# A change to a kernel

A Trainium2 kernel in raw Bass. Each change is traced through the code before it is run; then its result is given, and at the end why.

## The inputs

From the reference program:

~~~python
kernel_name = 'mk_lm_tower_d2_tok_ids768_r4_8aaa90'
~~~

The reference program's inputs, by name, type and shape:

~~~text
x: int32 [8, 512]
L0_tok_wte: float32 [50257, 192]
L0_tok_W_proj: float32 [512, 192]
L0_tok_ln_w: float32 [192]
L0_tok_ln_b: float32 [192]
L0_tok_W_val: float32 [512, 192]
L0_tok_W_out: float32 [192, 512]
L0_tok_trace0: float32 [8, 64, 64]
L0_attn_W_qkv: float32 [192, 576]
L0_attn_W_proj: float32 [192, 192]
L0_attn_b_proj: float32 [192]
L0_attn_proj_mat: float32 [44, 16]
L0_ffn_phi: float32 [192, 64, 1]
L0_ffn_scale: float32 [1]
L0_ffn_w1: float32 [64, 192, 768]
L0_ffn_b1: float32 [64, 768]
L0_ffn_w2: float32 [64, 768, 192]
L0_ffn_b2: float32 [64, 192]
L1_attn_w_qkv: float32 [192, 576]
L1_attn_b_qkv: float32 [576]
L1_attn_w_proj: float32 [192, 192]
L1_attn_b_proj: float32 [192]
L1_ffn_ln1_g: float32 [192]
L1_ffn_ln1_b: float32 [192]
L1_ffn_qkv_w: float32 [192, 576]
L1_ffn_qkv_b: float32 [576]
L1_ffn_proj_w: float32 [192, 192]
L1_ffn_proj_b: float32 [192]
L1_ffn_ln2_g: float32 [192]
L1_ffn_ln2_b: float32 [192]
L1_ffn_gate_w: float32 [192, 8]
L1_ffn_w1: float32 [8, 192, 768]
L1_ffn_b1: float32 [8, 768]
L1_ffn_w2: float32 [8, 768, 192]
L1_ffn_b2: float32 [8, 192]
~~~

## The kernel

This version passes the check below. Parts that the changes do not touch are left out, as marked.

~~~python
import concourse.bass as bass
from concourse import mybir
F32 = mybir.dt.float32
BF16 = mybir.dt.bfloat16
I32 = mybir.dt.int32
U32 = mybir.dt.uint32
ALU = mybir.AluOpType
ACT = mybir.ActivationFunctionType
AX = mybir.AxisListType
RED = bass.bass_isa.ReduceOp
P = 128
B, S, D = 8, 512, 192
T = S // P
NT = B * T
# ... lines 15 to 17 left out
NH, HD = 12, 16
NG, HG = 3, 4
NF = 44
NE, HID = 64, 768
NX = 8
KH = HID // P
# ... lines 24 to 26 left out
TR = 2 * P
NTILE = NT + NX - 1
# ... lines 29 to 32 left out
B2_AT = B1_AT + KH + 2
ROUTED = B2_AT + D
HEAD = 4
RW = HEAD + D
SLOT = 4 * (2 * HID + KH * D)
GE, RING = 4, 3
EXPERT = HID + HH + KH * D
H_AT, X_AT, C_AT = 0, 24576, 49152
R_AT = C_AT + 6144
E_AT = R_AT + 8 * SLOT
# ... lines 43 to 45 left out
        self.arena, self.at, self.end = arena, at, end
# ... lines 47 to 65 left out
class Link:
    def __init__(self, eng, sem, base=0):
        self.eng, self.sem, self.base, self.n = eng, sem, base, 0
    def __call__(self, ins):
        self.n += 1
        ins.then_inc(self.sem, 1)
        self.eng.wait_ge(self.sem, self.base + self.n)
# ... lines 73 to 87 left out
        with nc.Block(no_gpsimd_drain=True) as block:
            @block.gpsimd
            def _(pool):
                for a, b in runs:
                    pool.sem_clear(range(a, b))
# ... lines 93 to 98 left out
        self.sem, self.per, self.credit = SEMS.new(nc, name), per, credit
# ... lines 100 to 102 left out
    def wait(self, eng, b, k):
        eng.wait_ge(self.sem, b * self.per + (k + self.credit))
# ... lines 105 to 109 left out
    link(v.scalar_tensor_tensor(out=work, in0=dm, scalar=h / 2.0, in1=dm, op0=ALU.mult, op1=ALU.mult))
# ... lines 111 to 115 left out
    m.arena_t = nc.alloc_sbuf_tensor("arena", [P, END // 4], F32)
    m.arena = m.arena_t.ap()
    m.ps = nc.alloc_psum_tensor("ps", [P, 8, 512], F32).ap()
    c = Cut(m.arena, C_AT, R_AT)
    m.H = Cut(m.arena, H_AT, X_AT)(P, [B, T, D])
# ... lines 121 to 125 left out
    m.rstd = c(P, [B, T])
# ... lines 127 to 129 left out
    m.one = c(P, [1])
# ... lines 131 to 138 left out
def embed_and_trace(nc, m, io):
# ... lines 140 to 153 left out
    ps = m.ps
    sem = lambda name: SEMS.new(nc, name)
# ... lines 156 to 161 left out
    s_cp, s_c, s_y, s_yc, s_u, s_uc, s_g, s_gc, s_t, s_tc = (sem(n) for n in (
# ... lines 163 to 166 left out
    with nc.Block(no_gpsimd_drain=True) as block:
        @block.sync
        def _(sp):
            sp.dma_start(idx, io.x.rearrange("b (p t) -> p b t", t=T)).then_inc(s_idx, 16)
            for dst, src in ((lnw, io.tok_ln_w.partition_broadcast(P)), (lnb, io.tok_ln_b.partition_broadcast(P))):
                sp.dma_start(dst, src).then_inc(s_lw, 16)
            for dst, src in ((WpT, io.tok_WpT.rearrange("(c p) n -> p c n", c=NC)),
                             (WvT, io.tok_WvT.rearrange("(c p) n -> p c n", c=NC)),
                             (WoT, io.tok_WoT.rearrange("(h p) n -> p h n", h=TH)),
                             (Wp, io.tok_W_proj.rearrange("(k p) n -> p k n", p=P)),
                             (tr0, io.tok_trace0T.rearrange("h q p -> q h p"))):
                sp.dma_start(dst, src).then_inc(s_w, 16)
# ... lines 179 to 199 left out
        def _(v):
            v.memset(QT[:, :, :, :, 0], 0.0)
            v.wait_ge(s_lw, 32)
            def stats(b):
                link = Link(v, s_sk, 8 * b - (b > 0))
# ... lines 205 to 211 left out
            def rows(b):
# ... lines 213 to 219 left out
                link = Link(v, s_lk, b * 2)
# ... lines 221 to 255 left out
        def _(act):
# ... lines 257 to 262 left out
            def part(b):
# ... lines 264 to 266 left out
                act.activation(TS[j], ps[:, j, 0:2 * D].rearrange("p (u d) -> p u d", u=2),
                               ACT.Copy).then_inc(s_ts, 1)
                for c in range(NC):
                    act.wait_ge(s_qt, 2 * b + c + 1)
                    act.activation(QT[:, c, b, :, 1:P + 1], ps[0:DC, 2 + c, :].rearrange("p (t q) -> p t q", t=T),
                                   ACT.Copy).then_inc(s_qtc, 1)
# ... lines 273 to 278 left out
        def _(pe):
# ... lines 280 to 325 left out
            ins.then_inc(s_g, 1)
# ... lines 327 to 345 left out
def layer_norm_constants(nc, m, name):
# ... lines 347 to 349 left out
    dm, work, var, mean, rstd = flat(m.wk[0]), flat(m.wk[1]), flat(m.var), flat(m.mean), flat(m.rstd)
# ... lines 351 to 360 left out
def linear_attention(nc, m, io):
# ... lines 362 to 376 left out
    zrow, mask, little = g1(P, [2 * RW]), g1(2 * NF, [2, HD]), g1(P, [1])
    gmax, nstab = m.sc[:, 0:1], m.sc[:, 1:2]
    ps, xts = m.ps, io.la_xt
    sem = lambda name: SEMS.new(nc, name)
# ... lines 381 to 385 left out
    with nc.Block(no_gpsimd_drain=True) as block:
        @block.sync
        def _(sp):
# ... lines 389 to 397 left out
            sp.dma_start(io.routed_in[NX * PART * TR:(NX * PART + 1) * TR].rearrange("(p h) d -> p (h d)", h=2),
                         zrow).then_inc(m.zero_filled, 16)
        @block.gpsimd
        def _(pool):
# ... lines 402 to 408 stand in the diff
            pool.wait_ge(s_mask, 1)
            pool.affine_select(out=mask, in_=mask, compare_op=ALU.is_ge, fill=0.0, base=0,
                               pattern=[[-NF, 2], [0, HD]], channel_multiplier=1).then_inc(s_mask, 1)
            pool.wait_ge(s_mask, 2)
            pool.affine_select(out=mask, in_=mask, compare_op=ALU.is_ge, fill=0.0, base=NF - 1,
                               pattern=[[NF, 2], [0, HD]], channel_multiplier=-1).then_inc(s_mask, 1)
        @block.scalar
        def _(act):
            ln_s(act)
        @block.tensor
        def _(pe):
            pe.wait_ge(s_w, 16 * 11)
            for s in range(2):
                for c in range(NC):
                    for half in range(2):
                        ins = pe.matmul(ps[0:DC, 4 * s + 2 * c + half, 0:FH],
                                        WT[:, 2 * s + half, c * DC:(c + 1) * DC], BD, start=True, stop=True)
            ins.then_inc(s_wx, 1)
        @block.vector
        def _(v):
            ln_v(v)
            v.wait_ge(s_w, 16 * 11)
            for s in range(2):
                v.tensor_copy(Wx[:, s, :, 0:D], W[:, :, s * D:(s + 1) * D])
            v.wait_ge(s_wx, 1)
            v.tensor_scalar(Wx[:, :, :, D:FW].rearrange("p s c (h f) -> p (s c) h f", h=2),
                            ps[0:DC, 0:8, 0:FH].rearrange("p (n h) f -> p n h f", h=2), 0.5, None,
                            ALU.mult).then_inc(s_wxc, 1)
            v.wait_ge(s_mask, 3)
    def products(pe, b, j, t, kind, free, done):
        free.wait(pe, b, t - 1)
        for at, w, bank, to in ((0, D + FH, 0, 0), (D + FH, FH, 1, D)):
# ... lines 441 to 455 left out
    with nc.Block(no_gpsimd_drain=True) as block:
        @block.vector
        def _(v):
# ... lines 459 to 467 left out
            def batch(b, ahead):
                link = Link(v, s_lk, b * (3 * T))
# ... lines 470 to 488 left out
        def _(pool):
            pool.wait_ge(s_mx, 1)
            pool.partition_all_reduce(gmax, gmax, P, RED.max).then_inc(s_gm, 1)
        @block.scalar
        def _(act):
            xc.start(act)
            for j in range(2):
                act.sem_inc(s_xs[j], 1)
            with act.Fori(0, B // 2) as i:
                for j in range(2):
                    b = 2 * i + j
                    xt.wait(act, b, 1)
                    prev(act, kp, i, j)
                    act.wait_ge(s_xs[j], 16 * i + 1)
                    act.activation(XTs[j], ps[0:DC, 4:6, :], ACT.Copy).then_inc(xc.sem, 1)
        @block.sync
        def _(sp):
            with sp.Fori(0, B // 2) as i:
                for j in range(2):
                    b = 2 * i + j
                    xc.wait(sp, b, 1)
                    sp.dma_start(xts[bass.ds(b, 1)].rearrange("o p c s -> (o p) c s"), XTs[j]).then_inc(s_xs[j], 16)
            for j in range(2):
                sp.wait_ge(s_xs[j], 16 * (B // 2) + 1)
# ... lines 513 to 542 left out
    with nc.Block(no_gpsimd_drain=True) as block:
        @block.sync
        def _(sp):
            with sp.Fori(0, B // 2) as i:
                for j in range(2):
                    b = 2 * i + j
                    prev(sp, vp, i, j)
                    sp.dma_start(XTs[j], xts[bass.ds(b, 1)].rearrange("o p c s -> (o p) c s")).then_inc(xl[j], 16)
        @block.scalar
        def _(act):
            for s in (ke, kvs):
                s.start(act)
            def exp(b):
                keys = KD[:, bass.ds(b, 1), :, :].rearrange("p o t f -> p (o t f)")
                act.activation(keys, keys, ACT.Exp, bias=nstab).then_inc(ke.sem, 1)
            def store(b, j):
                kv.wait(act, b, 1)
                kvt.wait(act, b, 0)
                act.activation(KVs, ps[0:6 * HW, 2 + 2 * j:4 + 2 * j, 0:FH], ACT.Copy).then_inc(kvs.sem, 1)
# ... lines 562 to 653 left out
    with nc.Block(no_gpsimd_drain=True) as block:
        @block.sync
        def _(sp):
            with sp.Fori(0, B // 2) as i:
                for j in range(2):
                    b = 2 * i + j
                    prev(sp, qp, i, j)
                    sp.dma_start(XTs[j], xts[bass.ds(b, 1)].rearrange("o p c s -> (o p) c s")).then_inc(xq[j], 16)
                    prev(sp, num, i, j)
                    sp.dma_start(KX[j].rearrange("p w a k d -> p (w a k d)"),
                                 KVA[:, bass.ds(b, 1)].rearrange("p o w a k d -> p (o w a k d)")).then_inc(xk[j], 16)
        @block.vector
        def _(v):
# ... lines 667 to 669 left out
            def chain(b, link, t):
# ... lines 671 to 697 left out
            def batch(b, behind, last_behind):
                link = Link(v, s_qk, b * (4 * T))
# ... lines 700 to 804 left out
def soft_moe(nc, m, io):
    g1 = Cut(m.arena, X_AT, C_AT)
    g2 = Cut(m.arena, R_AT + 4 * RING * GE * EXPERT, END)
    CT = g1(NE, [B, S])
    YB, b2 = g1(NE, [B, D]), g1(NE, [D])
    two = lambda parts, shape: [g2(parts, shape) for _ in range(2)]
# ... lines 811 to 821 left out
    g2.at = shared
# ... lines 823 to 828 left out
    ps = m.ps
    sem = lambda name: SEMS.new(nc, name)
# ... lines 831 to 833 left out
    with nc.Block(no_gpsimd_drain=True) as block:
        @block.sync
        def _(sp):
            sp.dma_start(phi, io.sm_phi.rearrange("(c p) n o -> p c (n o)", c=NC)).then_inc(s_w, 16)
            sp.dma_start(scale, io.sm_scale.partition_broadcast(DC)).then_inc(s_w, 16)
            sp.dma_start(b2, io.sm_b2).then_inc(s_w, 16)
# ... lines 840 to 861 left out
        def _(act):
            ln_s(act)
            act.activation(nrm, m.var, ACT.Sqrt).then_inc(s_n, 1)
            act.wait_ge(s_sum, 1)
            act.activation(phisq[:, 0, :], ps[0:DC, 0, 0:NE], ACT.Sqrt).then_inc(s_nr, 1)
        @block.tensor
        def _(pe):
            pe.wait_ge(s_sq, 1)
            pe.wait_ge(s_ch, 1)
            for c in range(NC):
                ins = pe.matmul(ps[0:DC, 0, 0:NE], ones, phisq[:, c, :], start=(c == 0), stop=(c == NC - 1))
            ins.then_inc(s_sum, 1)
    S1 = lambda n: Signal(nc, f"sm_{n}", 1, 2)
    xb, xt, xc, lg, lc, ln, dt, dn, dnc, cx, cc, ct, ctc, xs, xsc = (S1(n) for n in (
# ... lines 876 to 886 left out
    with nc.Block(no_gpsimd_drain=True) as block:
        @block.vector
        def _(v):
            for s in (xb, mx, dt, dnc, cx, cc, xsc):
                s.start(v)
            link = Link(v, s_lk)
# ... lines 893 to 1004 left out
        def _(sp):
            for g in range(RING):
                for part in range(2):
                    ring_load(sp, m, io, B1, g, part)
        @block.gpsimd
        def _(pool):
            pool.memset(pick, 0.0).then_inc(s_pick, 1)
            pool.wait_ge(s_pick, 1)
            pool.affine_select(out=pick, in_=pick, compare_op=ALU.not_equal, fill=1.0, base=0,
                               pattern=[[-1, GE], [0, 32]], channel_multiplier=1).then_inc(s_pick, 1)
            pool.wait_ge(s_pick, 2)
    NGR = NE // GE
    st, hp, gl, tp, tc, yp, yc = (Signal(nc, f"sm_{n}", 1, 2) for n in (
        "slots_staged", "hidden", "gelu", "hidden_turned", "hidden_turned_copied", "expert_out", "out_copied"))
    s_y = [nc.alloc_semaphore(f"sm_out_stored{j}") for j in range(2)]
# ... lines 1020 to 1022 left out
    with nc.Block(no_gpsimd_drain=True) as block:
# ... lines 1024 to 1103 left out
        def _(sp):
            for g in range(RING, NGR):
                if g == RING:
                    hp.wait(sp, g - RING, 1)
                    ring_load(sp, m, io, B1, g, 0)
                if g + 1 < NGR:
                    hp.wait(sp, g + 1 - RING, 1)
                    ring_load(sp, m, io, B1, g + 1, 0)
                yp.wait(sp, g - RING, 1)
                ring_load(sp, m, io, B1, g, 1)
        @block.gpsimd
        def _(pool):
            ysf.start(pool)
            for g in range(NGR):
                j = g % 2
                yc.wait(pool, g, 1)
                for q in range(GE):
                    pool.dma_start(ydram[GE * g + q], YS[j][32 * q:32 * q + B, :]).then_inc(s_y[j], 16)
                pool.wait_ge(s_y[j], 16 * GE * (g // 2 + 1))
                pool.sem_inc(ysf.sem, 1)
            pool.dma_start(YB, ydram).then_inc(s_ty, 16)
            pool.wait_ge(s_ty, 16)
    m.mix = CT, YB, b2
def quantised_attention(nc, m, io):
# ... lines 1128 to 1139 left out
    after = g2.at
# ... lines 1141 to 1148 left out
    s_qkv, c_exp, nci, pmax, s_p, s_o = (sc[:, n:n + 1] for n in range(22, 28))
    am3, scl3, inv3, s_out = (sc[:, n:n + 1] for n in range(28, 32))
    ps = m.ps
    sem = lambda name: SEMS.new(nc, name)
    CT, YB, b2 = m.mix
# ... lines 1154 to 1166 left out
    with nc.Block(no_gpsimd_drain=True) as block:
# ... lines 1168 to 1196 left out
        def _(pe):
            yo.start(pe)
            pe.wait_ge(s_b, 1)
            for b in range(B):
                cst.wait(pe, b, 1)
                hh.wait(pe, b, -1)
                for t in range(T):
                    ins = pe.matmul(ps[:, b % 2 * T + t, 0:D], CS[:, b, t * P:(t + 1) * P], YE[:, b, :],
                                    start=True, stop=True)
                ins.then_inc(yo.sem, 1)
        @block.vector
        def _(v):
# ... lines 1209 to 1241 left out
            for k in range(NP):
                mix(2 * k)
                l(mix(2 * k + 1))
                two = slice(2 * k, 2 * k + 2)
                mean, rstd, work = (flat(a[:, two, :]) for a in (m.mean, m.rstd, m.wk[1]))
# ... lines 1247 to 1265 left out
        def _(act):
# ... lines 1267 to 1270 left out
            for k in range(NP):
                two = slice(2 * k, 2 * k + 2)
# ... lines 1273 to 1290 left out
    with nc.Block(no_gpsimd_drain=True) as block:
# ... lines 1292 to 1369 left out
        def _(pool):
            pool.wait_ge(s_mx, 1)
            pool.partition_all_reduce(am2, am2, P, RED.max).then_inc(s_mr, 1)
# ... lines 1373 to 1424 left out
    with nc.Block(no_gpsimd_drain=True) as block:
# ... lines 1426 to 1458 left out
        def _(pool):
            for j in range(2):
                pool.memset(QM[j].rearrange("p h s -> p (h s)").bitcast(F32), 0.0).then_inc(s_qz, 1)
# ... lines 1462 to 1466 left out
    s_a, s_b, s_c, s_ln, s_bp, s_bt, s_bc, s_q = (sem(f"qa_shift_{n}") for n in (
# ... lines 1468 to 1474 left out
    with nc.Block(no_gpsimd_drain=True) as block:
# ... lines 1476 to 1520 left out
        def _(pool):
            nbs.start(pool)
            for b in range(B):
                for n in range(N1):
                    pool.wait_ge(s_lk, b * N1 + (n + 1))
                    ex.wait(pool, b, n - 3)
                    pool.tensor_scalar(nb[n % 4], MXq[:, b, 2 * (n % 2):2 * (n % 2) + 2, at_head(n // 2)], c_exp, -1.0,
                                       ALU.mult, ALU.mult).then_inc(nbs.sem, 1)
            pool.wait_ge(s_b, 1)
            pool.partition_all_reduce(pmax, pmax, P, RED.max).then_inc(s_c, 1)
# ... lines 1531 to 1562 left out
    with nc.Block(no_gpsimd_drain=True) as block:
# ... lines 1564 to 1584 left out
        def _(pool):
            pool.wait_ge(s_bc, 2)
            shift_rows(pool, (2, 3), s_q2)
        @block.scalar
        def _(act):
            act.wait_ge(s_a, 2)
            act.activation(W_, rows(RS), ACT.Ln, scale=s_p).then_inc(s_ln, 1)
            act.wait_ge(s_bt, 2)
            act.activation(BT[:, 4:8, :].rearrange("p (u b) s -> p u (b s)", u=2),
                           ps[0:3 * NH, 2:4, :].bitcast(BF16), ACT.Copy).then_inc(s_bc, 1)
            for b in range(2, B):
                act.activation(TV[:, b, :], VF[:, b, :, :].rearrange("p t d -> p (t d)"), ACT.Identity, bias=magic,
                               scale=inv2[:, 2:3]).then_inc(s_vt, 1)
        @block.tensor
        def _(pe):
            pe.wait_ge(s_bp, 1)
            pe.wait_ge(s_a, 9)
            out = ps[0:3 * NH, 0:4, :].bitcast(BF16)
            for b in range(B):
                for t in range(T):
                    at = b % 2 * S + t * P
                    ins = pe.transpose(out[:, b // 2, at:at + P],
                                       BP[:, b * T + t, :, :].rearrange("p h k -> p (h k)"), m.identb)
                if b % 4 == 3:
                    ins.then_inc(s_bt, 1)
        @block.sync
        def _(sp):
            for j in range(2):
                spread(sp, j, j)
            sp.wait_ge(s_bc, 2)
            shift_rows(sp, (0, 1), s_q)
# ... lines 1616 to 1622 left out
    s_om, s_f, s_g, s_e = (sem(f"qa_{n}") for n in ("out_max", "final_max", "final_max_of_all", "final_chain"))
    with nc.Block(no_gpsimd_drain=True) as block:
        @block.sync
        def _(sp):
            with sp.Fori(1, B // 2) as i:
                for j in range(2):
                    prev(sp, av, i, j)
                    spread(sp, 2 * i + j, j)
# ... lines 1631 to 1678 left out
        def _(act):
            pe_.start(act)
            c_reg = act.alloc_register("qa_c_exp_turned")
            act.reg_load(c_reg, c_exp[0:1, :].bitcast(I32))
            for b in range(B):
                for n in range(NU):
                    st.wait(act, b, n + 1)
                    rd.wait(act, b, n - 2)
                    act.activation(PF[n % 3], ps[:, 2 * (n % 3):2 * (n % 3) + 2, :].rearrange("p a s -> p (a s)"),
                                   ACT.Exp, scale=c_reg).then_inc(pe_.sem, 1)
        @block.vector
        def _(v):
            rd.start(v)
            of.start(v)
            def out(b, j, g):
                OFb = OF[:, bass.ds(b, 1), g, :].rearrange("p o s -> p (o s)")
                av.wait(v, b, 2 * HG * (g + 1))
                v.tensor_scalar(OFb, ps[:, 6 + (j + g) % 2, :], s_o, None, ALU.mult).then_inc(of.sem, 1)
# ... lines 1697 to 1699 left out
            def batch(b, j, behind):
                for n in range(NU):
                    pe_.wait(v, b, n + 1)
                    av.wait(v, b, n - 2)
                    v.tensor_scalar(PB[n % 3], PF[n % 3], MAGIC, MAGIC, ALU.add, ALU.subtract).then_inc(rd.sem, 1)
# ... lines 1705 to 1716 left out
            v.tensor_reduce(am3, OM, AX.XY, ALU.max).then_inc(s_f, 1)
            v.wait_ge(s_g, 1)
# ... lines 1719 to 1722 left out
        def _(pool):
            pool.wait_ge(s_f, 1)
            pool.partition_all_reduce(am3, am3, P, RED.max).then_inc(s_g, 1)
# ... lines 1726 to 1731 left out
NW = 4
RANK = 2 * D
def routed_attention(nc, m, io):
    g2 = Cut(m.arena, R_AT, END)
    ST_ = [[g2(KR + 3, [NH, S], BF16) for _ in range(2)] for _ in range(2)]
    gx = Cut(m.arena, X_AT, C_AT)
    X, XA, XT2 = [gx(P, [T, D]) for _ in range(2)], [gx(P, [T, RW]) for _ in range(2)], gx(DC, [NC, S])
    gw, lg_, lb_, gb2 = gx(DC, [NC, NX]), gx(P, [D]), gx(P, [D]), gx(DC, [2, NC])
    LG, VM = gx(P, [T, NX]), gx(P, [B * T, NX])
    IX, IF, OH, RK = gx(P, [T, NX], U32), gx(P, [2, T]), gx(P, [2, T, NX]), gx(P, [T, NX])
    MB, before, allb = gx(P, [T + 1, NX], BF16), gx(P, [P], BF16), gx(P, [P], BF16)
    io8, part0, row0 = gx(P, [NX]), gx(P, [NX]), gx(P, [NX])
    mean2, rstd2, var2, half2, wk2 = gx(P, [T]), gx(P, [T]), gx(P, [T]), gx(P, [T]), [gx(P, [T]) for _ in range(2)]
    POS = [gx(P, [2, T], I32) for _ in range(2)]
    CI, NTE, EA, EB = gx(P, [NX], I32), gx(P, [NX]), gx(P, [NX]), gx(P, [NX])
# ... lines 1747 to 1753 stand in the diff
    TMP, OQ = fx(P, [NG, S]), [fx(P, [NG, S], BF16) for _ in range(2)]
    OF, WPb, inv3, s_out, magic, weights_end = m.quantised
    MX = g2(P, [B, T, NH])
# ... lines 1757 to 1761 left out
    g2.at = max(g2.at, weights_end)
# ... lines 1763 to 1768 left out
    ps, ra = m.ps, m.wk[1]
    parts = io.ra_parts
    sem = lambda name: SEMS.new(nc, name)
# ... lines 1772 to 1789 left out
    def split_maxima(pool, b):
        rows = slice(b * T, (b + 1) * T)
        for k in range(3):
            pool.tensor_copy(BP[:, rows, k, :], M[:, rows, :]).then_inc(s_c, 1)
            pool.wait_ge(s_c, 5 * b + 2 * k + 1)
            if k < 2:
                pool.tensor_tensor(M[:, rows, :], M[:, rows, :], BP[:, rows, k, :], ALU.subtract).then_inc(s_c, 1)
                pool.wait_ge(s_c, 5 * b + 2 * k + 2)
    def turn_parts(pe, b, t, bank):
        at = b % 2 * S + t * P
# ... lines 1800 to 1806 left out
    def load_stacks(eng, b, j, done, sides=(0, 1)):
        one = slice(b, b + 1) if isinstance(b, int) else bass.ds(b, 1)
# ... lines 1809 to 1812 left out
    with nc.Block(no_gpsimd_drain=True) as block:
        @block.vector
        def _(v):
# ... lines 1816 to 1818 left out
            def round_out(b):
                to.wait(v, b, 1)
                pr.wait(v, b, -1)
                v.tensor_scalar(OQ[b % 2], TMP, MAGIC, None, ALU.subtract).then_inc(oq.sem, 1)
# ... lines 1823 to 1833 left out
            def constants(some, part):
                flat = lambda a: a[:, some, :].rearrange("p b t -> p (b t)")
                work, rstd, var, spread = (flat(a) for a in (m.wk[1], m.rstd, m.var, m.wk[2]))
# ... lines 1837 to 1899 left out
        def _(act):
# ... lines 1901 to 1929 left out
            for b in range(B):
                for k in range(2):
                    act.wait_ge(s_wr[k], 16 * 3 * b + 1)
                for s in range(2 * NC):
# ... lines 1934 to 1941 left out
                    act.activation(PT[k][0][:, c, :], bank, ACT.Copy).then_inc(qc.sem, 1)
                for k in range(2):
                    rest.wait(act, b, k + 1)
                    act.activation(PT[k][1], QK[k], ACT.Copy).then_inc(p1.sem, 1)
# ... lines 1946 to 1962 left out
            for u in range(AHEAD // 2):
                act.wait_ge(s_bt, u + 1)
                act.activation(*turned_parts(u, 4 + u), ACT.Copy).then_inc(s_bc, 1)
            act.activation(spare, m.one, ACT.Exp)
        @block.gpsimd
        def _(pool):
# ... lines 1969 to 1971 left out
            def split(b):
                for k in range(2):
                    qc.wait(pool, b, 2 * k + 2)
                    pool.tensor_tensor(QK[k], QK[k], PT[k][0], ALU.subtract).then_inc(rest.sem, 1)
                for k in range(2):
                    p1.wait(pool, b, k + 1)
                    pool.tensor_tensor(PT[k][2], QK[k], PT[k][1], ALU.subtract).then_inc(p2.sem, 1)
            pool.iota(io8, [[1, NX]], base=0, channel_multiplier=0, allow_small_or_imprecise_dtypes=True)
# ... lines 1980 to 1987 stand in the diff
            pool.memset(before, 1.0).then_inc(s_gc, 1)
            pool.wait_ge(s_gc, 1)
            pool.affine_select(out=before, in_=before, compare_op=ALU.is_gt, fill=0.0, base=0,
                               pattern=[[1, P]], channel_multiplier=-1).then_inc(s_gc, 1)
# ... lines 1992 to 2123 left out
    g4 = Cut(m.arena, mark, END)
# ... lines 2125 to 2129 left out
    os_, sh, ot, pr, xx = S1("out_copied", NG), S1("sums_placed", NG), S1("out_normalised"), \
        S1("projected", 2), S1("x_stored", 2)
    s_l3 = sem("ra_out_chain")
# ... lines 2133 to 2140 stand in the diff
    m.XM = [m.after_rows(P, [2, HEAD + 2 * P]) for _ in range(2)]
    m.WR = [wcut(P, [ROUTED]) for _ in range(NW)]
    m.wl = [nc.alloc_semaphore(f"re_weights_loaded{r}") for r in range(NW)]
    xd = io.routed_in
# ... lines 2145 to 2156 stand in the diff
            load_weights(sp, io, m, 1)
            at = [tile_at(sp, m, n) for n in range(2)]
            for k in range(2):
# ... lines 2160 to 2165 stand in the diff
                s.start(pe)
            def scores(b, j, e):
                g, c = e // 2 // T, e // 2 % T
# ... lines 2169 to 2197 left out
            def ranks(p, bank):
                mk.wait(pe, p, 1)
# ... lines 2200 to 2205 left out
            def batch(b, j, behind, ahead=True):
                for n in range(NS):
# ... lines 2208 to 2216 left out
                    if c == 0:
                        if g == 2:
                            os_.wait(pe, b, 1)
                        elif g == 0:
                            os_.wait(pe, b, -1)
                            if b > 1:
                                lc.wait(pe, b - 2, 1)
# ... lines 2224 to 2264 left out
            po.wait(pe, B - 2, 1)
            ranks(B - 1, 5)
        @block.scalar
        def _(act):
            ex.start(act)
            def turned_copy(p, c, bank):
                gt.wait(act, p, c + 1)
# ... lines 2272 to 2277 stand in the diff
                    av.wait(act, b, e // 2 - 1)
# ... lines 2279 to 2293 stand in the diff
                s.start(v)
            v.wait_ge(s_bt, B // 2)
            v.tensor_copy(*turned_parts(B // 2 - 1, 7)).then_inc(s_bc, 1)
            chain, gate = Link(v, s_l3), Link(v, s_gl)
            def add_projection(b, bank=None, last=False):
# ... lines 2299 to 2311 left out
                gate(ins)
            def constants(p):
                ln_constants(v, gate, m.ST[:, p, :, :], wk2[0], wk2[1], mean2, var2)
                v.tensor_scalar(var2, var2, 1.0 / D, EPS, ALU.mult, ALU.add).then_inc(gv.sem, 1)
# ... lines 2316 to 2322 stand in the diff
                ins.then_inc(xa.sem, 1)
            def scale_last():
                p = B - 1
                gt.wait(v, p, 2)
                rows = XA[p % 2][:, :, HEAD:RW]
                v.tensor_tensor(rows, rows, lg_[:, None, :].to_broadcast([P, T, D]), ALU.mult).then_inc(s_gb, 1)
                v.wait_ge(s_gb, 2 * p + 1)
                v.tensor_tensor(rows, rows, lb_[:, None, :].to_broadcast([P, T, D]), ALU.add).then_inc(s_gb, 1)
            def logits(p, bank):
# ... lines 2332 to 2335 left out
                v.tensor_scalar(LG, ps[:, bank, 0:T * NX].rearrange("p (t n) -> p t n", t=T), 1.0, None, ALU.mult
                                ).then_inc(lc.sem, 1)
            def best_two(p):
                lc.wait(v, p, 1)
                for t in range(T):
                    ins = v.max(VM[:, p * T + t, :], LG[:, t, :])
                gate(ins)
# ... lines 2343 to 2348 stand in the diff
                v.tensor_tensor(MB[:, 0:T, :], OH[:, 0, :, :], OH[:, 1, :, :], ALU.add).then_inc(mk.sem, 1)
            def read_ranks(p, bank):
                rk.wait(v, p, 1)
                ranks = ps[:, bank, RANK:RANK + (T + 1) * NX].rearrange("p (t x) -> p t x", x=NX)
                gate(v.tensor_tensor(RK, ranks[:, 0:T, :], row0[:, None, :].to_broadcast([P, T, NX]), ALU.add))
                gate(v.tensor_tensor(row0, ranks[:, T, :], row0, ALU.add))
            def places(p):
                for k in range(2):
                    ins = v.tensor_tensor(OH[:, k, :, :], OH[:, k, :, :], RK, ALU.mult)
# ... lines 2358 to 2364 stand in the diff
                for t in range(T):
                    chain(v.tensor_scalar(rows[:, t, :], m.H[:, b, t, :], m.mean[:, b, t:t + 1], m.rstd[:, b, t:t + 1],
                                          ALU.subtract, ALU.mult))
                chain(v.tensor_tensor(rows, rows, bp[:, None, :].to_broadcast([P, T, D]), ALU.add))
# ... lines 2369 to 2397 left out
            gate(v.tensor_scalar(CI, CI, 8, None, ALU.logical_shift_right))
            gate(v.tensor_copy(NTE, CI))
            x, y, step = NTE, EA, 1
            while step < NX:
                v.tensor_copy(y[:, 0:step], x[:, 0:step])
                gate(v.tensor_tensor(y[:, step:NX], x[:, step:NX], x[:, 0:NX - step], ALU.add))
                x, y, step = y, (EB if y is EA else EA), 2 * step
            passed = CMP2
            gate(v.tensor_tensor(passed, ioT[:, :, None].to_broadcast([P, NTILE, NX]),
# ... lines 2407 to 2422 stand in the diff
                gv.wait(pool, p, 1)
                pool.tensor_tensor(rstd2, var2, half2, ALU.pow).then_inc(gr.sem, 1)
            def scale(p):
                gt.wait(pool, p, 2)
                pool.tensor_tensor(XA[p % 2][:, :, HEAD:RW], XA[p % 2][:, :, HEAD:RW],
                                   lg_[:, None, :].to_broadcast([P, T, D]), ALU.mult).then_inc(s_gb, 1)
# ... lines 2429 to 2460 stand in the diff
    return sp.value_load(m.TID[0:1, n:n + 1], min_val=0, max_val=NX * PART)
def load_rows(sp, io, m, n, at):
    rows = io.routed_in.rearrange("(n p h) d -> n p h d", p=P, h=2)[bass.ds(at, 1)].rearrange("o p h d -> (o p) h d")
    sp.dma_start(m.XM[n % 2][:, :, 0:RW], rows).then_inc(m.xm[n % 2], 16)
    sp.dma_start(m.XM[n % 2][:, :, RW:HEAD + 2 * P], rows[:, :, HEAD + P:RW]).then_inc(m.xm[n % 2], 16)
def load_weights(sp, io, m, n):
# ... lines 2467 to 2484 stand in the diff
        def _(sp):
            def next_rows(n):
# ... lines 2487 to 2489 left out
            for n in range(2, NW):
                load_weights(sp, io, m, n)
            for n in range(2, NW):
                next_rows(n)
            for n in range(NW, NTILE):
                next_rows(n)
                yc.wait(sp, n - NW, 1)
                load_weights(sp, io, m, n)
# ... lines 2498 to 2509 stand in the diff
        def _(pe):
            for s in (xt, hp, yp):
                s.start(pe)
            def turn_rows(n):
                pe.wait_ge(xm[n % 2], 32 * (n // 2 + 1))
                xc.wait(pe, n, 0)
                for c in range(2):
                    for h in range(2):
                        at = c * TR + h * P
                        ins = pe.transpose(ps[:, 0, at:at + P], XM[n % 2][:, h, HEAD + c * P:HEAD + (c + 1) * P], m.ident)
                ins.then_inc(xt.sem, 1)
            def hidden(n):
                j, wr = n % 2, WR[n % NW]
                pe.wait_ge(wl[n % NW], 16 * (n // NW + 1))
# ... lines 2524 to 2528 left out
                for i in range(3):
# ... lines 2530 to 2533 left out
                    ins.then_inc(hp.sem, 1)
            def out(n):
                j, wr = n % 2, WR[n % NW]
                gl.wait(pe, n, 3)
                yc.wait(pe, n, 0)
# ... lines 2539 to 2554 left out
        def _(act):
            gl.start(act)
            for n in range(NTILE):
                j = n % 2
                yp.wait(act, n, -1)
                for i in range(3):
                    hp.wait(act, n, i + 1)
                    for k in (i, i + 3):
                        at = B1_AT + k
                        ins = act.activation(HT[j][:, k, :], unit(k), ACT.Gelu, bias=WR[n % NW][:, at:at + 1])
                    ins.then_inc(gl.sem, 1)
        @block.vector
# ... lines 2567 to 2629 stand in the diff
    stages = [embed_and_trace, linear_attention, soft_moe, quantised_attention,
              routed_attention, routed_experts]
    for stage in stages:
# ... lines 2633 to 2639 left out
def routed_rows(w1, b1, w2, b2):
# ... lines 2641 to 2644 left out
    return np.concatenate([w1[:, 0:P, :], rest, by_unit(w2), by_unit(b1), np.zeros((NX, P, 2), np.float32), every],
                          axis=2)
# ... lines 2647 to 2664 left out
def kernel(**inputs):
# ... lines 2666 to 2668 left out
    nc = bacc.Bacc("TRN2", target_bir_lowering=False, num_devices=1)
    io, arrays = Mem(), {}
    for name, a in layouts(**{k: np.asarray(v) for k, v in inputs.items()}).items():
# ... lines 2672 to 2678 stand in the diff
~~~

## The check

Each version is built for the chip and then run in the instruction-level simulator with its race detector on. The run must end, and the outputs must be finite and agree with the reference within bounds. A version can fail by a data race, a semaphore race, a deadlock, NaN or inf, wrong values, a read of memory that it has not written, or a refusal by the build. The simulator fills memory that was never written with NaN and refuses most reads of bytes that still belong to an earlier tile.

## Change 1, to the kernel above

~~~diff
--- before.py
+++ after.py
@@ -402,7 +402,7 @@
             pool.memset(BD, 0.0).then_inc(s_bd, 1)
             pool.memset(zrow, 0.0).then_inc(s_zr, 1)
             pool.wait_ge(s_zr, 1)
-            pool.iota(zrow.bitcast(I32).rearrange("p (h w) -> p h w", h=2)[:, :, 0], [[1, 2]], base=2 * NT * P,
+            pool.iota(zrow.bitcast(I32).rearrange("p (h w) -> p h w", h=2)[:, :, 0], [[1, 2]], base=NT * P,
                       channel_multiplier=2).then_inc(s_bd, 1)
             pool.memset(little, 1e-4)
             pool.memset(mask, 1.0).then_inc(s_mask, 1)
@@ -1747,7 +1747,7 @@
     ioT, CMP2 = gx(P, [NTILE]), gx(P, [NTILE, NX])
     TF, TG = gx(P, [NTILE]), gx(P, [NTILE])
     m.TE, m.TID = gx(P, [NTILE], I32), gx(P, [NTILE], I32)
-    m.GT, d = gx(P, [B * T, 2]), gx(P, [B * T])
+    m.TEf, GD, G0, minus1 = gx(P, [NTILE]), gx(P, [T]), gx(P, [T]), gx(P, [T])
     to_row = [a.bitcast(I32)[:, :, 0] for a in XA]
     fx = Cut(m.arena, g2.at + 5 * 4 * T * NH * 2 * HD, END)
     V = g2(P, [B, T * NH * 2 * HD])
@@ -1980,8 +1980,7 @@
             pool.iota(part0, [[PART * TR, NX]], base=0, channel_multiplier=0, allow_small_or_imprecise_dtypes=True)
             pool.iota(row0, [[PART * TR, NX]], base=0, channel_multiplier=0, allow_small_or_imprecise_dtypes=True)
             pool.iota(ioT, [[1, NTILE]], base=0, channel_multiplier=0, allow_small_or_imprecise_dtypes=True)
-            for j in range(2):
-                pool.memset(XA[j][:, :, 1:HEAD], 0.0)
+            pool.memset(minus1, -1.0)
             pool.memset(half2, -0.5)
             pool.memset(MB[:, T, :], 0.0)
             pool.memset(allb, 1.0)
@@ -2133,8 +2132,10 @@
     SG = lambda n, per=1: Signal(nc, f"ra_gate_{n}", per, 0)
     gv, gr, xa, gt, gc, lp, lc, mk, rk, po = SG("var"), SG("rstd"), SG("rows_normed"), SG("rows_turned", 2), \
         SG("rows_turned_copied", 2), SG("logits"), SG("logits_copied"), SG("masks"), SG("ranks"), SG("places")
-    s_gl, s_gb, s_ir, s_d, s_e, s_te = (sem(f"ra_gate_{n}") for n in (
-        "chain", "rows_scaled", "return_rows_set", "gap", "gap_exp", "tile_tables"))
+    s_gl, s_gb, s_hd, s_d, s_e, s_te = (sem(f"ra_gate_{n}") for n in (
+        "chain", "rows_scaled", "headers", "gap", "gap_exp", "tile_tables"))
+    m.stored = nc.alloc_semaphore("stream_stored")
+    out_rows = lambda b: io.out[b * S:(b + 1) * S].rearrange("(p t) d -> p t d", t=T)
     s_sc = [nc.alloc_semaphore(f"ra_rows_sent{k}") for k in range(2)]
     wcut = Cut(m.arena, R_AT, E_AT)
     m.after_rows = Cut(m.arena, E_AT, END)
@@ -2145,12 +2146,18 @@
     with nc.Block(no_gpsimd_drain=True) as block:
         @block.sync
         def _(sp):
+            def store_stream(sp, p):
+                lc.wait(sp, p, 1)
+                sp.dma_start(out_rows(p), m.H[:, p, :, :]).then_inc(m.stored, 16)
             load_stacks(sp, 1, 1, sl[1])
             for b in range(2, B):
                 prev(sp, st, b // 2, b % 2)
                 load_stacks(sp, b, b % 2, sl[b % 2])
                 sp.wait_ge(s_bc, b // 2 + 1)
                 shift_rows(sp, b)
+                if b > 2:
+                    store_stream(sp, b - 3)
+            store_stream(sp, B - 3)
             av.wait(sp, B - 1, NS)
             sp.wait_ge(s_te, 1)
             load_weights(sp, io, m, 0)
@@ -2160,6 +2167,8 @@
                 sp.wait_ge(s_sc[k], 16 * T * B)
             for n in range(2):
                 load_rows(sp, io, m, n, at[n])
+            store_stream(sp, B - 2)
+            store_stream(sp, B - 1)
         @block.tensor
         def _(pe):
             for s in (st, av, pr):
@@ -2272,6 +2281,9 @@
                 lp.wait(act, p, 0)
                 act.activation(XT2[:, c, :], ps[0:DC, bank, :], ACT.Identity, bias=gb2[:, 1, c:c + 1],
                                scale=gb2[:, 0, c:c + 1]).then_inc(gc.sem, 1)
+            def gap_exp(p):
+                act.wait_ge(s_d, p + 1)
+                act.activation(GD, GD, ACT.Exp).then_inc(s_e, 1)
             for b in range(B):
                 for e in range(2 * NS):
                     st.wait(act, b, e + 1)
@@ -2279,15 +2291,14 @@
                     act.activation(PF[e // 2 % 2][:, 2 * (e % 2):2 * (e % 2) + 2, :],
                                    ps[:, 2 * (e % 3):2 * (e % 3) + 2, :], ACT.Exp, scale=HD ** -0.5
                                    ).then_inc(ex.sem, 1)
+                    if b > 1 and e == 7:
+                        gap_exp(b - 2)
                     if b and e in (19, 21):
                         turned_copy(b - 1, e // 2 - 9, 7 - b % 2)
+            gap_exp(B - 2)
             turned_copy(B - 1, 0, 0)
             turned_copy(B - 1, 1, 2)
-            act.wait_ge(s_sc[1], 16 * T * (B - 1))
-            act.wait_ge(s_gb, 2 * B)
-            act.activation(XA[B % 2][:, :, HEAD:RW], XA[1 - B % 2][:, :, HEAD:RW], ACT.Copy).then_inc(s_gb, 1)
-            act.wait_ge(s_d, 1)
-            act.activation(d, d, ACT.Exp).then_inc(s_e, 1)
+            gap_exp(B - 1)
         @block.vector
         def _(v):
             for s in (os_, ot, xx):
@@ -2316,7 +2327,7 @@
             def norm(p):
                 gr.wait(v, p, 1)
                 if p > 1:
-                    v.wait_ge(s_sc[1], 16 * T * (p - 1))
+                    v.wait_ge(s_sc[p % 2], 16 * 2 * T * (p // 2))
                 for t in range(T):
                     ins = v.tensor_scalar(XA[p % 2][:, t, HEAD:RW], X[p % 2][:, t, :], mean2[:, t:t + 1],
                                           rstd2[:, t:t + 1], ALU.subtract, ALU.mult)
@@ -2343,6 +2354,7 @@
                 for t in range(T):
                     ins = v.max_index(IX[:, t, :], VM[:, p * T + t, :], LG[:, t, :])
                 gate(ins)
+                v.tensor_copy(XA[p % 2][:, :, 3], IX[:, :, 0])
                 gate(v.tensor_copy(IF, IX[:, :, 0:2].rearrange("p t k -> p k t")))
                 gate(v.tensor_tensor(OH, io8[:, None, None, :].to_broadcast([P, 2, T, NX]),
                                      IF[:, :, :, None].to_broadcast([P, 2, T, NX]), ALU.is_equal))
@@ -2358,7 +2370,7 @@
                 gate(ins)
                 gate(v.tensor_reduce(IF, OH, AX.X, ALU.add))
                 if p > 1:
-                    v.wait_ge(s_sc[1], 16 * T * (p - 1))
+                    v.wait_ge(s_sc[p % 2], 16 * 2 * T * (p // 2))
                 v.tensor_copy(POS[p % 2], IF).then_inc(po.sem, 1)
             for b in range(B):
                 j, rows = b % 2, X[b % 2]
@@ -2407,16 +2419,12 @@
                                  x[:, None, :].to_broadcast([P, NTILE, NX]), ALU.is_ge))
             gate(v.tensor_reduce(TF, passed, AX.X, ALU.add))
             v.tensor_scalar(m.TE, TF, NX - 1.0, None, ALU.min)
+            v.tensor_scalar(m.TEf, TF, NX - 1.0, None, ALU.min)
             gate(v.tensor_tensor(passed, passed, NTE[:, None, :].to_broadcast([P, NTILE, NX]), ALU.mult))
             gate(v.tensor_reduce(TG, passed, AX.X, ALU.add))
             gate(v.tensor_tensor(TG, ioT, TG, ALU.subtract))
             gate(v.scalar_tensor_tensor(out=TG, in0=TF, scalar=float(PART), in1=TG, op0=ALU.mult, op1=ALU.add))
             v.tensor_scalar(m.TID, TG, float(NX * PART), None, ALU.min).then_inc(s_te, 1)
-            v.tensor_tensor(d, VM[:, :, 1], VM[:, :, 0], ALU.subtract).then_inc(s_d, 1)
-            v.wait_ge(s_e, 1)
-            gate(v.tensor_scalar(m.GT[:, :, 1], d, 1.0, None, ALU.add))
-            gate(v.reciprocal(m.GT[:, :, 0], m.GT[:, :, 1]))
-            gate(v.tensor_tensor(m.GT[:, :, 1], m.GT[:, :, 0], d, ALU.mult))
         @block.gpsimd
         def _(pool):
             def rstd(p):
@@ -2429,32 +2437,42 @@
                 pool.wait_ge(s_gb, 2 * p + 1)
                 pool.tensor_tensor(XA[p % 2][:, :, HEAD:RW], XA[p % 2][:, :, HEAD:RW],
                                    lb_[:, None, :].to_broadcast([P, T, D]), ALU.add).then_inc(s_gb, 1)
-            def send(p, k, source=None):
-                a = p % 2 if source is None else source
-                pool.iota(to_row[a], [[1, T]], base=k * NT * P + p * S, channel_multiplier=T).then_inc(s_ir, 1)
-                pool.wait_ge(s_ir, 2 * p + k + 1)
-                pool.wait_ge(s_gb, 2 * p + 2)
-                po.wait(pool, p, 1)
-                if source is not None:
-                    pool.wait_ge(s_gb, 2 * p + 3)
+            def gap(p):
+                mk.wait(pool, p, 1)
+                pool.tensor_tensor(GD, VM[:, p * T:p * T + T, 1], VM[:, p * T:p * T + T, 0], ALU.subtract).then_inc(s_d, 1)
+            def gates(p):
+                head = XA[p % 2]
+                pool.iota(to_row[p % 2], [[1, T]], base=p * S, channel_multiplier=T)
+                pool.wait_ge(s_e, p + 1)
+                pool.tensor_tensor(G0, GD, m.one.to_broadcast([P, T]), ALU.add).then_inc(s_hd, 1)
+                pool.wait_ge(s_hd, 4 * p + 1)
+                pool.tensor_tensor(G0, G0, minus1, ALU.pow).then_inc(s_hd, 1)
+                pool.wait_ge(s_hd, 4 * p + 2)
+                pool.tensor_tensor(head[:, :, 1], GD, G0, ALU.mult).then_inc(s_hd, 1)
+                pool.wait_ge(s_hd, 4 * p + 3)
+                pool.tensor_tensor(head[:, :, 2], G0, head[:, :, 1], ALU.subtract).then_inc(s_hd, 1)
+            def send(p, k):
+                if k == 0:
+                    pool.wait_ge(s_hd, 4 * p + 4)
+                    pool.wait_ge(s_gb, 2 * p + 2)
+                    po.wait(pool, p, 1)
                 for t in range(T):
                     pool.indirect_dma_start(xd, bass.IndirectOffsetOnAxis(ap=POS[p % 2][:, k, t:t + 1], axis=0),
-                                            XA[a][:, t, :], None).then_inc(s_sc[k], 16)
+                                            XA[p % 2][:, t, :], None).then_inc(s_sc[p % 2], 16)
             split_maxima(pool, B - 2)
             split_maxima(pool, B - 1)
             rstd(0)
             scale(0)
             pool.wait_ge(m.padded, 16 * NX)
-            for p in range(B - 1):
+            for p in range(B):
+                gap(p)
+                gates(p)
                 send(p, 0)
-                rstd(p + 1)
-                pool.wait_ge(s_sc[0], 16 * T * (p + 1))
+                if p + 1 < B:
+                    rstd(p + 1)
                 send(p, 1)
                 if p + 1 < B - 1:
                     scale(p + 1)
-            pool.wait_ge(s_sc[1], 16 * T * (B - 1))
-            send(B - 1, 0)
-            send(B - 1, 1, B % 2)
             for k in range(2):
                 pool.wait_ge(s_sc[k], 16 * T * B)
 def tile_at(sp, m, n):
@@ -2467,18 +2485,20 @@
     x = sp.value_load(m.TE[0:1, n:n + 1], min_val=0, max_val=NX - 1)
     sp.dma_start(m.WR[n % NW], io.re_w[bass.ds(x, 1)].rearrange("o p w -> (o p) w")).then_inc(m.wl[n % NW], 16)
 def routed_experts(nc, m, io):
-    ps, GT, WR, wl = m.ps, m.GT, m.WR, m.wl
-    xd, yd = io.routed_in, io.routed_out
+    ps, WR, wl = m.ps, m.WR, m.wl
     sem = lambda name: SEMS.new(nc, name)
     w = m.after_rows
     two = lambda shape: [w(P, shape) for _ in range(2)]
     XM, XT, HT, YM = m.XM, two([2, TR]), two([KH, TR]), two([2, D])
     back = [w(P, [2], I32) for _ in range(4)]
+    GN = [w(P, [2]) for _ in range(4)]
+    YB = two([2, D])
     xm = m.xm
     m.ym = [nc.alloc_semaphore(f"re_rows_stored{j}") for j in range(2)]
     S2 = lambda n, per=1: Signal(nc, f"re_t_{n}", per, 2 * per)
     xt, xc, hp, gl, yp, yc, yf = S2("rows_turned"), S2("rows_turned_copied"), S2("hidden", 3), S2("gelu", 3), \
         S2("out"), S2("out_copied"), S2("out_buffer_free")
+    s_gn = sem("re_gate_chain")
     unit = lambda k: ps[:, 1 + k, 0:TR]
     with nc.Block(no_gpsimd_drain=True) as block:
         @block.sync
@@ -2498,12 +2518,13 @@
         @block.gpsimd
         def _(pool):
             yf.start(pool)
+            pool.wait_ge(m.stored, 16 * B)
             for n in range(NTILE):
                 j = n % 2
                 yc.wait(pool, n, 1)
                 for h in range(2):
-                    pool.indirect_dma_start(yd, bass.IndirectOffsetOnAxis(ap=back[n % 4][:, h:h + 1], axis=0),
-                                            YM[j][:, h, :], None).then_inc(m.ym[j], 16)
+                    pool.indirect_dma_start(io.out, bass.IndirectOffsetOnAxis(ap=back[n % 4][:, h:h + 1], axis=0),
+                                            YM[j][:, h, :], None, compute_op=ALU.add).then_inc(m.ym[j], 16)
                 pool.wait_ge(m.ym[j], 32 * (n // 2 + 1))
                 pool.sem_inc(yf.sem, 1)
         @block.tensor
@@ -2567,63 +2588,42 @@
         def _(v):
             xc.start(v)
             yc.start(v)
+            link = Link(v, s_gn)
             def rows(n):
                 xt.wait(v, n, 1)
                 if n >= 4:
                     yf.wait(v, n, -3)
-                v.tensor_copy(back[n % 4], XM[n % 2].bitcast(I32)[:, :, 0])
+                head = XM[n % 2]
+                v.tensor_copy(back[n % 4], head.bitcast(I32)[:, :, 0])
+                link(v.scalar_tensor_tensor(out=GN[n % 4], in0=head[:, :, 3], scalar=m.TEf[:, n:n + 1], in1=head[:, :, 2],
+                                            op0=ALU.is_equal, op1=ALU.mult))
+                v.tensor_tensor(GN[n % 4], GN[n % 4], head[:, :, 1], ALU.add)
                 hp.wait(v, n, -3)
                 v.tensor_copy(XT[n % 2].rearrange("p c q -> p (c q)"), ps[:, 0, :]).then_inc(xc.sem, 1)
             def out(n):
+                gate = GN[n % 4]
+                hp.wait(v, n, 1)
+                b2 = WR[n % NW][:, B2_AT:B2_AT + D]
+                for h in range(2):
+                    ins = v.tensor_scalar(YB[n % 2][:, h, :], b2, gate[:, h:h + 1], None, ALU.mult)
+                link(ins)
                 yp.wait(v, n, 1)
                 yf.wait(v, n, -1)
-                b2 = WR[n % NW][:, B2_AT:B2_AT + D]
-                v.tensor_tensor(YM[n % 2], ps[:, 7, 0:2 * D].rearrange("p (h d) -> p h d", h=2),
-                                b2[:, None, :].to_broadcast([P, 2, D]), ALU.add).then_inc(yc.sem, 1)
+                for h in range(2):
+                    ins = v.scalar_tensor_tensor(out=YM[n % 2][:, h, :], in0=ps[:, 7, h * D:(h + 1) * D],
+                                                 scalar=gate[:, h:h + 1], in1=YB[n % 2][:, h, :], op0=ALU.mult, op1=ALU.add)
+                ins.then_inc(yc.sem, 1)
             rows(0)
             rows(1)
             for n in range(NTILE):
                 if n + 2 < NTILE:
                     rows(n + 2)
                 out(n)
-    Y = Cut(m.arena, R_AT, E_AT)(P, [B, 2, T, D])
-    s_g = [nc.alloc_semaphore(f"re_rows_back{b}") for b in range(B)]
-    s_a, s_f = sem("re_sum_chain"), sem("re_sum_ready")
-    s_o = nc.alloc_semaphore("out_stored")
-    rows_of = lambda a: a.rearrange("(p t) d -> p t d", t=T)
-    with nc.Block(no_gpsimd_drain=True) as block:
-        @block.vector
-        def _(v):
-            link = Link(v, s_a)
-            for b in range(B):
-                v.wait_ge(s_g[b], 32)
-                for k in range(2):
-                    for t in range(T):
-                        ins = v.scalar_tensor_tensor(out=m.H[:, b, t, :], in0=Y[:, b, k, t, :],
-                                                     scalar=GT[:, T * b + t, k:k + 1], in1=m.H[:, b, t, :],
-                                                     op0=ALU.mult, op1=ALU.add)
-                    if k:
-                        ins.then_inc(s_f, 1)
-                    else:
-                        link(ins)
-        @block.sync
-        def _(sp):
-            for b in range(B):
-                for k in range(2):
-                    at = (k * B + b) * S
-                    sp.dma_start(Y[:, b, k, :, :], rows_of(yd[at:at + S])).then_inc(s_g[b], 16)
-        @block.scalar
-        def _(act):
-            for b in range(B):
-                act.wait_ge(s_f, b + 1)
-                act.dma_start(rows_of(io.out[b]), m.H[:, b, :, :]).then_inc(s_o, 16)
-            act.wait_ge(s_o, 16 * B)
 def kernel_program(nc, io):
     io.sm_scratch = nc.dram_tensor("sm_scratch", [NE, B, D], F32).ap()
     io.la_xt = nc.dram_tensor("la_xt", [B, DC, NC, S], F32).ap()
     io.ra_parts = nc.dram_tensor("ra_parts", [B, 2, 3, NC, DC, S], BF16).ap()
     io.routed_in = nc.dram_tensor("routed_in", [(NX * PART + 1) * TR, RW], F32).ap()
-    io.routed_out = nc.dram_tensor("routed_out", [2 * NT * P + TR, D], F32).ap()
     SEMS.held.clear()
     m = Mem()
     setup(nc, m, io)
@@ -2672,7 +2672,7 @@
         arrays[f"in_{name}_dram"] = a = np.ascontiguousarray(a)
         io.__dict__[name] = nc.dram_tensor(f"in_{name}_dram", a.shape, mybir.dt.from_np(a.dtype),
                                            kind="ExternalInput").ap()
-    io.out = nc.dram_tensor("out_0_dram", (B, S, D), F32, kind="ExternalOutput").ap()
+    io.out = nc.dram_tensor("out_0_dram", (NT * P + TR, D), F32, kind="ExternalOutput").ap()
     kernel_program(nc, io)
     r = run_bass_kernel_spmd(nc, [arrays], core_ids=[0])
-    return r.results[0]["out_0_dram"]
+    return r.results[0]["out_0_dram"][0:NT * P].reshape(B, S, D)
~~~

### Trace

1. Hunks in order.
 - `zrow` iota: base becomes NT*P.
 - `m.GT, d` become `m.TEf, GD, G0, minus1` in the `gx` cut.
 - The header memset becomes `minus1`.
 - `s_ir` becomes `s_hd`; `m.stored` and `out_rows` are new.
 - sync gains `store_stream`.
 - scalar gains `gap_exp(p)`; its old tail copy and exp go.
 - The `norm` and `places` waits move to `s_sc[p % 2]`.
 - `best_two` writes XA column 3, and the tables write `m.TEf`.
 - gpsimd gains `gap` and `gates`, and `send` changes.
 - Experts: accumulating scatter into `io.out`, new `GN`, `YB`, `s_gn`, bank 7 read with a gate.
 - The final summing block and `routed_out` go; `out` grows by TR rows and is sliced.

2. Sizes. B=8, T=4, NT=32, P=128, TR=256, NTILE=39. After `E_AT`, `YB` adds 2*2*192*4=3072 bytes and `GN` 4*32=128, each piece rounded up to 32. END is left out, so the total cannot be formed. The region holds about 27 KiB from E_AT=141312.

3. Counts on `s_sc`. Parity j takes 2T=8 DMAs per p, 128 per p. `norm(2)` waits 16*8*1=128, all of p=0. `norm(7)` waits 384, which is p=1,3,5. The final wait 16*T*B=512 equals 4*128. Could the next same-parity sends fill an earlier wait? `send(p,0)` waits `po`, which `places(p)` increments after its own wait, so no. This closes.

4. Header reuse. gpsimd writes `to_row[p % 2]` with no `s_sc` wait of its own. Could the sends of p-2 still be reading? `gap(p)` has `mk.wait(pool, p, 1)`; mk comes from `best_two(p)`, which needs logits of rows normed after `v.wait_ge(s_sc[p % 2], ...)`. Ordered transitively. Column 3, written by vector after the same wait, precedes mk's increment on that queue. Columns 1 and 2 finish before `s_hd` reaches 4p+4. The iota carries no increment. The Trainium skill says each Q7 core takes up instruction N+1 after its own share of N, and an instruction completes only when all cores are done, so the 4p+4 increment covers the iota too. Closed.

5. Chain in `gates`. GD is written by gpsimd (`s_d`), exponentiated by scalar (`s_e`), then read. G0 = 1+d; wait 4p+1; power -1; wait 4p+2; column 1 = d/(1+d); wait 4p+3; column 2 = (1-d)/(1+d). `gap(p+1)` overwrites GD after the 4p+3 wait. `m.one` is [P,1], broadcast to [P,T]; its write is in left-out lines, and scalar already used it in this stage. `minus1` and `half2` are set together. Closed.

6. Gate meaning. `GN = (col3 == TEf) * col2 + col1`: first choice gives 1/(1+d), second gives d/(1+d). TEf comes from TF on all partitions, and `m.TE` from the same expression. Dummy and padding rows have columns 1 to 3 zero, so gate 0. Values agree with the removed sum.

7. Order on scalar. `gap_exp(b-2)` at e=7 covers p=0..5; the tail covers 6 and 7. Does rstd form a cycle? `rstd(p+1)` follows `gates(p)`, which needs scalar at batch p+2, e=7; the rows it feeds reach `turned_copy(p+1)` at e=19 of that batch. At the end `gap_exp(B-2)` precedes `turned_copy(B-1, ...)`. For e=7, `mk(p)` must come without scalar going further. The tensor queue holds `lc.wait(pe, b - 2, 1)` at the first product of batch b, so logits come first. The vector batch order is left out; nothing printed closes a cycle.

8. `store_stream` on sync. At b=3 it waits `lc(0)`, with stacks up to batch 3 already requested. `lc(0)` is required by batch 2's first product, so it needs nothing sync issues later. `store_stream(5)` waits `lc(5)` with batch 7 loaded. `m.H[:, p]` is read only after logits, and its former last writer, the final block, is gone. Stores total 8*16=128; gpsimd waits `m.stored` 16*B=128 before any accumulate. Plain store against accumulate is therefore ordered.

9. Accumulate. The Trainium skill allows accumulation only from GpSimd, asks for unique indices within a DMA, and warns that concurrent accumulates on the same bytes lose additions. A token goes to two different experts, so to two different tiles; `pool.wait_ge(m.ym[j], 32 * (n // 2 + 1))` separates tiles. Within a tile, h=0 and h=1 hold distinct tokens. A padding row carries NT*P + 2p + h, distinct over p and h when the fill is tile aligned; the fill loop is left out, and the printed dummy fill is aligned. The largest index NT*P+255 is inside NT*P+256.

10. Who writes `out` rows NT*P.. before the accumulate reads them? `out_rows` stops at NT*P, so no printed line does. Padding adds 0 to whatever is there. The returned slice `[0:NT*P]` drops these rows and nothing but the accumulate reads them on chip. If the output buffer starts as NaN and the simulator polices an accumulate's destination, this fails; if not, no real row is touched. The Trainium skill does not say how an output tensor starts. This stays open.

11. Expert vector queue. `rows(n)`: the first GN write is linked, and the second reads it after the wait. The header reads precede the `xc` increment, as the `back` copy did. `out(n)`: GN[n%4] was finished two rows earlier with a linked instruction in between (for the last tile, `out(n-1)`'s link). `hp.wait(v, n, 1)` proves the weights landed, since the tensor queue waits `wl` first; `rows(n+2)` already waits for all of tile n's hidden, so no new stall. YB is linked before it is read. The PSUM operand is bank 7 only, one PSUM tensor input, in1 in SBUF. Both h reads precede `yc`, which frees bank 7 and the weight slot.

12. Index and tile reuse. `back` and GN have four slots; `yf.wait(v, n, -3)` frees tile n-4's indices before rewriting. `yf.wait(v, n, -1)` frees YM. `m.TEf` lies in the X region, untouched by `after_rows`. Closed.

13. Weighing. Ordering, counts and values close on the printed lines. The riskiest new access among real rows is the accumulate into `io.out`, closed by `pool.wait_ge(m.stored, 16 * B)` and the per-tile `m.ym` wait. The remaining doubt is the read of unwritten spare rows, which would show as NaN or an unwritten read; they are sliced off, so a pass is forecast with moderate confidence.

Verdict before the run: it passes the check (chance of passing: 60 in 100).

### Result

The version passed the check. It also gave the right result on a Trainium2 chip.

## Why change 1 passed

A near version failed with a data race:

~~~text
RaceCondition: Single-core race (core 0)
WRITE(arena) without proper synchronization with prior op READ(arena) which is DVE instruction #2589, but this WRITE is only synchronized with DVE instructions through #2588.
[cut]
~~~

From that version to this one:

~~~diff
--- before.py
+++ after.py
@@ -2493,5 +2493,5 @@
     back = [w(P, [2], I32) for _ in range(4)]
     GN = [w(P, [2]) for _ in range(4)]
-    YB = w(P, [2, D])
+    YB = two([2, D])
     xm = m.xm
     m.ym = [nc.alloc_semaphore(f"re_rows_stored{j}") for j in range(2)]
@@ -2606,5 +2606,5 @@
                 b2 = WR[n % NW][:, B2_AT:B2_AT + D]
                 for h in range(2):
-                    ins = v.tensor_scalar(YB[:, h, :], b2, gate[:, h:h + 1], None, ALU.mult)
+                    ins = v.tensor_scalar(YB[n % 2][:, h, :], b2, gate[:, h:h + 1], None, ALU.mult)
                 link(ins)
                 yp.wait(v, n, 1)
@@ -2612,5 +2612,5 @@
                 for h in range(2):
                     ins = v.scalar_tensor_tensor(out=YM[n % 2][:, h, :], in0=ps[:, 7, h * D:(h + 1) * D],
-                                                 scalar=gate[:, h:h + 1], in1=YB[:, h, :], op0=ALU.mult, op1=ALU.add)
+                                                 scalar=gate[:, h:h + 1], in1=YB[n % 2][:, h, :], op0=ALU.mult, op1=ALU.add)
                 ins.then_inc(yc.sem, 1)
             rows(0)
~~~

The tightest place is the reuse of `YB` on the vector engine. `out(n)` writes it with two `tensor_scalar` instructions, links them, then reads it in two `scalar_tensor_tensor` instructions. Those carry only `ins.then_inc(yc.sem, 1)`, on which vector itself does not wait.

While `n + 2 < NTILE`, `rows(n + 2)` stands between two `out` calls, and its `link` puts a vector wait behind the earlier reads. With NTILE = 39, `rows(38)` is the last, run before `out(36)`. `out(37)` follows `out(36)` directly, and `hp.wait(v, n, 1)` concerns the tensor engine.

With one `YB`, the write in `out(37)` was therefore covered only through the link in `out(36)`, just before the reads. The message fits: synchronized "through #2588", READ at #2589. Likely #2588 is the linked `tensor_scalar` and #2589 the first `scalar_tensor_tensor`; no names are printed.

`YB = two([2, D])` cures it. `out(37)` writes `YB[1]`, last read by `out(35)`, which `rows(38)`'s link covers. `out(38)` writes `YB[0]`, last read by `out(36)`, which `out(37)`'s link covers.

The deciding rule comes from the message: the checker wants an overwrite on the same engine synchronized past the earlier read. The near version on a chip: not run.

The trace in hindsight. Step 11 was the deciding one, and it closed only write-before-read: "YB is linked before it is read". It never tested the overwrite of `YB` against the earlier tile's reads, so the real risk was not closed.

Step 11's "`rows(n+2)` already waits for all of tile n's hidden" is false for n = 37 and 38: no such `rows` call exists, which is the gap the near version fell into.

Step 2's "about 27 KiB" is off: the printed buffers total 26752 bytes, 26.1 KiB, before each piece is rounded up to 32 bytes.

Steps 5, 7 and 9 rested partly on left-out lines (`m.one`, vector's batch order, the padding fill). Step 10's doubt about the spare `out` rows is settled by both passes, simulator and chip.

To carry over. When a scratch buffer is added to a software-pipelined loop on one engine, check its overwrite against the previous trip's reads, above all in the last trips, where the prefetch call that carried the covering wait no longer runs.
